# A change to a kernel

A Trainium2 kernel in raw Bass. Each change is traced through the code before it is run; then its result is given, and at the end why.

## The inputs

From the reference program:

~~~python
kernel_name = 'mk_cond_resid_d1_seqx_r2_7e819d'
_drawn_inputs = setup_inputs
def setup_inputs(seed: int=0):
    np.random.seed(seed)
    _w = jnp.asarray
    def _rec_inputs():
        import jax
        import jax.numpy as jnp
        _rk = jax.random.key(seed)
        x = -0.000125 + 0.9999 * jax.random.normal(jax.random.fold_in(_rk, 1), (8, 512, 512), jnp.float32)
        _lenS = 512 - jax.random.randint(jax.random.fold_in(_rk, 7), (8,), 0, max(1, 512 // 4) + 1, jnp.int32)
        _lenS2 = 512 - jax.random.randint(jax.random.fold_in(_rk, 8), (8,), 0, max(1, 512 // 4) + 1, jnp.int32)
        cond_1024 = -0.00493535 + 1.00056 * jax.random.normal(jax.random.fold_in(_rk, 11), (8, 512), jnp.float32)
        return (x, cond_1024)
    x, cond_1024 = _rec_inputs()
    def _L0_cond_setup():
        import jax, jax.numpy as jnp
        import numpy as np
        import math
        N, T, D, H = (64, 256, 512, 512)
        def lstm_forward(x, h0, Wx, Wh, b):
            Hd = h0.shape[1]
            xW = jnp.einsum('ntd,dg->ntg', x, Wx) + b
            c0 = jnp.zeros_like(h0)
            def step(carry, xw_t):
                prev_h, prev_c = carry
                a = xw_t + prev_h @ Wh
                i = jax.nn.sigmoid(a[:, :Hd])
                f = jax.nn.sigmoid(a[:, Hd:2 * Hd])
                o = jax.nn.sigmoid(a[:, 2 * Hd:3 * Hd])
                g = jnp.tanh(a[:, 3 * Hd:])
                next_c = f * prev_c + i * g
                next_h = o * jnp.tanh(next_c)
                return ((next_h, next_c), next_h)
            (_, _), hs = jax.lax.scan(step, (h0, c0), jnp.swapaxes(xW, 0, 1))
            return jnp.swapaxes(hs, 0, 1)
        key = jax.random.key(seed)
        k1, k2, k3, k4 = jax.random.split(key, 4)
        x = jax.random.normal(k1, (N, T, D), dtype=jnp.float32)
        h0 = jax.random.normal(k2, (N, H), dtype=jnp.float32)
        Wx = jax.random.normal(k3, (D, 4 * H), dtype=jnp.float32) / math.sqrt(D)
        Wh = jax.random.normal(k4, (H, 4 * H), dtype=jnp.float32) / math.sqrt(H)
        b = jnp.zeros((4 * H,), dtype=jnp.float32)
        return {'x': x, 'h0': h0, 'Wx': Wx, 'Wh': Wh, 'b': b}
    _L0_cond_all = _L0_cond_setup()
    _L0_cond_in = {k: v for k, v in _L0_cond_all.items() if k in ('Wx', 'Wh', 'b')}
    del _L0_cond_all
    return {'x': x, 'cond_1024': cond_1024, 'L0_cond_Wx': _L0_cond_in['Wx'], 'L0_cond_Wh': _L0_cond_in['Wh'], 'L0_cond_b': _L0_cond_in['b']}
def setup_inputs(seed=0):
    import zlib
    import numpy as np
    out = dict(_drawn_inputs(seed))
    spreads = {'L0_cond_b': (0.0, 0.1)}
    factors = {}
    for name, (base, spread) in spreads.items():
        noise = np.random.default_rng([zlib.crc32(name.encode()), seed]).standard_normal(out[name].shape)
        drawn = base * np.exp(spread * noise) if base else spread * noise
        out[name] = jnp.asarray(drawn.astype(out[name].dtype))
    for name, factor in factors.items():
        out[name] = (out[name] * factor).astype(out[name].dtype)
    return out
~~~

## The kernel

This version passes the check below. Lines that stand in the diff are not repeated here, as marked.

~~~python
import concourse.bass as bass
from concourse import mybir
from contextlib import ExitStack
def lstm_residual_kernel(nc, x, h0, wx, wh, b, out):
    fp32, fp16, i32 = mybir.dt.float32, mybir.dt.float16, mybir.dt.int32
    ALU = mybir.AluOpType
    ACT = mybir.ActivationFunctionType
    AX = mybir.AxisListType
    ds = bass.ds
    P = 128
    N, T, D = x.shape
    H = wh.shape[0]
    K = H // P
    GATES = 4
    TILES = GATES * H // P
    CUTS = ((0, 1), (1, 3), (3, 4))
    CUT_TILE = (0, 4, 12)
    WIDTHS = tuple(e - f for f, e in CUTS)
    C = len(CUTS)
    ST = P // N
    BLOCKS = T // ST
    CHUNK_BLOCKS = 4
    CT = CHUNK_BLOCKS * ST
    CW = CT * N
    UNROLL = K
    GROUPS = ST // UNROLL
# ... lines 27 to 37 stand in the diff
    WH, WX, X, H0 = range(4)
    def cut_tiles(cut):
        return range(CUT_TILE[cut], CUT_TILE[cut] + GATES * WIDTHS[cut])
    def cut_raw(w, cut):
        return w.rearrange("p k (g c) -> p k g c", g=GATES)[:, :, :, CUTS[cut][0] * P:CUTS[cut][1] * P]
    def cut_columns(w, cut):
        tiles = cut_tiles(cut)
        return w[:, :, tiles[0] * P:(tiles[-1] + 1) * P].rearrange("p k (g c) -> p k g c", g=GATES)
    ctx = ExitStack()
    with ctx:
        def sb(name, shape, dt):
            return ctx.enter_context(nc.sbuf_tensor(name, shape, dt))
        def pb(name, shape, dt):
            return ctx.enter_context(nc.psum_tensor(name, shape, dt))
        def sem(name):
            return ctx.enter_context(nc.semaphore(name))
        wh_parts = sb("wh_parts", [P, 2, K, TILES * P], fp16)
        wh_hi, wh_lo = wh_parts[:, 0, :, :], wh_parts[:, 1, :, :]
        x_late = wh_parts[:, :, :, :].rearrange("p s k n -> p (s k n)").bitcast(fp32).rearrange("p (s d) -> p s d", d=D)
        wx_hi = sb("wx_hi", [P, K, TILES * P], fp16)
        wx_lo = sb("wx_lo", [P, K, TILES * P], fp16)
        proj = sb("proj", [P, RING, TILES, N], fp32)
        flat_proj = proj[:, :, :, :].rearrange("p t n b -> p (t n b)")
# ... lines 61 to 72 stand in the diff
        gates = [sb(f"gates{v}", [P, (GATES + 1) * GC[v]], fp32) for v in range(C)]
        summed = [sb(f"summed{v}", [P, GATES * GC[v]], fp32) for v in range(C)]
        products = [sb(f"products{v}", [P, 2 * GC[v]], fp32) for v in range(C)]
# ... lines 76 to 81 stand in the diff
        h0_rows = sb("h0_rows", [N, H], fp32)
        h0_parts = sb("h0_parts", [P, K, 2, N], fp16)
        h0_sum = sb("h0_sum", [P, TILES, N], fp32)
        most = sb("most", [P, 4], fp32)
        most_parts = sb("most_parts", [P, 2 + 2 * K], fp32)
        top = sb("top", [4, 1], fp32)
        top_diag = sb("top_diag", [4, 4], fp32)
        power = sb("power", [P, 4], fp32)
        scale = sb("scale", [P, 4], fp32)
        half_scale = sb("half_scale", [P, 4], fp32)
        unit = sb("unit", [P, 1], fp32)
        bias_unit = sb("bias_unit", [P, 1], fp32)
        bias_unit_half = sb("bias_unit_half", [P, 1], fp32)
        proj_tmp = sb("proj_tmp", [P, 2], fp32)
        proj_unit = sb("proj_unit", [P, 1], fp32)
        h0_unit = sb("h0_unit", [P, 1], fp32)
# ... lines 98 to 103 stand in the diff
            return rec[cut][:, 0:GATES * WIDTHS[cut] * COLS].rearrange("p (n s b) -> p n s b", s=COLS // N, b=N)[:, :, 0:2, :]
        XT_BANKS = (p_xt, p_out)
        PROJ_BANKS = (p_proj, p_out)
        s_wx_in = [sem(f"wx_in{k}") for k in range(K)]
        s_wh_in = [sem(f"wh_in{k}") for k in range(K)]
        s_small_in = sem("small_in")
        s_x_late = sem("x_late")
        s_x_in = sem("x_in")
        s_consts = sem("consts")
        s_small_t = sem("small_t")
        s_most = sem("most_done")
        s_dve = sem("dve_setup")
        s_most_t = sem("most_t")
        s_top = sem("top_ready")
        s_power = sem("power_psum")
        s_scales = sem("scales_ready")
        s_wx_hi = sem("wx_hi_ready")
        s_wh_hi = sem("wh_hi_ready")
        s_wx_split = sem("wx_split")
        s_wh_split = sem("wh_split")
# ... lines 124 to 133 stand in the diff
        s_rec = [sem(f"rec{v}") for v in range(C)]
        s_h = [sem(f"h{v}") for v in range(C)]
        s_summed = sem("summed_ready")
        s_gates = sem("gates_ready")
        s_products = sem("products_ready")
        s_cell = sem("cell_ready")
# ... lines 140 to 146 stand in the diff
        PROJ, XT, OUT = 1, 2, 4
        xt_end = BLOCKS - AHEAD
        proj_end = BLOCKS - CHUNK_BLOCKS
        SEGMENTS = [(0, 1, PROJ | XT), (1, xt_end, PROJ | XT | OUT),
                    (xt_end, proj_end, PROJ | OUT), (proj_end, BLOCKS, OUT)]
        block = ctx.enter_context(nc.Block())
        @block.sync
        def _(sp):
            for k in range(K):
                sp.dma_start(wx_raw[:, k, :], wx[k * P:(k + 1) * P, :]).then_inc(s_wx_in[k], 16)
            sp.dma_start(b_rows[:, :], b.rearrange("(n c) -> n c", c=P)).then_inc(s_small_in, 16)
            sp.dma_start(h0_rows[:, :], h0).then_inc(s_small_in, 16)
            for n in range(N):
                sp.dma_start(x_late[n * ST:(n + 1) * ST, :, :],
                             x[n, XRING * ST:, :].rearrange("(s t) d -> t s d", t=ST)).then_inc(s_x_late, 16)
            for n in range(N):
                sp.dma_start(x_rows[n * ST:(n + 1) * ST, :, :],
                             x[n, 0:XRING * ST, :].rearrange("(s t) d -> t s d", t=ST)).then_inc(s_x_in, 16 * 6)
# ... lines 165 to 171 stand in the diff
                                 ).then_inc(s_stored, 16)
            with sp.Fori(0, XRING) as blk:
                store(blk)
                for n in range(N):
                    sp.dma_start(x_rows[n * ST:(n + 1) * ST, ds(blk % XRING, 1), :].rearrange("p s d -> p (s d)"),
# ... lines 177 to 183 stand in the diff
            pool.wait_ge(s_consts, 1)
# ... lines 185 to 235 stand in the diff
                for i, (w, xt) in enumerate(((wx_hi, xt_hi), (wx_hi, xt_lo), (wx_lo, xt_hi))):
                    m = nc.tensor.matmul(bank[:, :], w[:, k, w_col], xt[:, k, x_col],
                                         start=(k == 0 and i == 0), stop=(k == K - 1 and i == 2))
                if k == K - 1:
                    m.then_inc(s_proj_psum, 1)
            def recur(cut, of, parts, first=0, end=None):
                for i, n in list(enumerate(cut_tiles(cut)))[first:end]:
                    for k in range(*CUTS[of]):
                        for w in (wh_hi, wh_lo):
                            m = nc.tensor.matmul(rec[cut][:, i * COLS:(i + 1) * COLS], w[:, k, n * P:(n + 1) * P],
                                                 parts[:, k, :, :].rearrange("p s b -> p (s b)")
# ... lines 247 to 253 stand in the diff
                t = nc.tensor.transpose(p_set[:, TILES + k * N:TILES + (k + 1) * N],
                                        h0_rows[:, k * P:(k + 1) * P], ident[0:N, 0:N])
            t.then_inc(s_small_t, 1)
            for bank in rec:
                for n in range(2):
                    m = nc.tensor.matmul(bank[:, n * P:(n + 1) * P], ident[:, :], ident[:, :],
                                         start=(n == 0), stop=True, skip_group_check=True)
            m.then_inc(s_bank_set, 1)
            pe.wait_ge(s_most, 1)
            nc.tensor.transpose(p_out[0:4, 0:P], most[:, :], ident[:, :]).then_inc(s_most_t, 1)
            pe.wait_ge(s_top, 1)
# ... lines 265 to 276 stand in the diff
            for cut in range(C):
                tiles = cut_tiles(cut)
                pe.wait_ge(s_wx_split, cut + 1)
                with pe.Fori(max(tiles[0], 2) // 2, min(tiles[-1] + 1, TILES - 2) // 2) as pair:
                    for i in range(2):
                        pe.wait_ge(s_proj, pair * 2 + i - 1)
                        project_tile(pair * 2 + i, i)
            pe.wait_ge(s_wh_split, 1)
            for n in range(TILES):
                for k in range(K):
                    for i, w in enumerate((wh_hi, wh_lo)):
                        m = nc.tensor.matmul(p_set[:, n * 2 * N:(n + 1) * 2 * N], w[:, k, n * P:(n + 1) * P],
                                             h0_parts[:, k, :, :].rearrange("p s b -> p (s b)"),
                                             start=(k == 0 and i == 0), stop=(k == K - 1 and i == 1))
            m.then_inc(s_h0_prod, 1)
# ... lines 292 to 298 stand in the diff
                    with pe.Fori(0, GROUPS) as group:
                        step0 = pe.snap(blk * ST + group * UNROLL)
                        for u in range(UNROLL):
                            h_in = h_parts[(u + 1) % 2]
                            pe.wait_ge(s_h[0], step0 + u + 1)
                            recur(0, 0, h_in)
                            pe.wait_ge(s_seeded, step0 + u + 1)
                            recur(1, 0, h_in)
                            pe.wait_ge(s_h[1], step0 + u + 1)
                            recur(0, 1, h_in)
                            recur(1, 1, h_in, 0, K)
                            pe.wait_ge(s_h[2], step0 + u + 1)
                            recur(0, 2, h_in).then_inc(s_rec[0], 1)
                            recur(1, 1, h_in, K, 2 * K)
                            recur(1, 2, h_in).then_inc(s_rec[1], 1)
                            for of in range(C):
# ... lines 315 to 333 stand in the diff
                for g0, g1, by in ((0, 3, half_scale), (3, 4, scale)):
                    a = nc.scalar.activation(cut_columns(wx_hi, cut)[:, :, g0:g1, :], cut_raw(wx_raw, cut)[:, :, g0:g1, :],
# ... lines 336 to 345 stand in the diff
                nc.scalar.activation(to.rearrange("p (q t) n b -> p q t (n b)", t=ST),
                                     bank[:, :].rearrange("p (q b t) -> p q t b", b=N, t=ST),
                                     ACT.Identity, scale=proj_unit[:, 0:1],
                                     bias=b_scaled[:, ds(tile % TILES, 1)]).then_inc(s_proj, 1)
            def seed(cut, step):
                tiles = cut_tiles(cut)
                return nc.scalar.activation(
                    rec_parts(cut), proj[:, ds(step % RING, 1), tiles[0]:tiles[-1] + 1, :].rearrange("p t n b -> p (t n) b")
                    .unsqueeze(2).broadcast_to([P, len(tiles), 2, N]), ACT.Copy)
            act.wait_ge(s_scales, 1)
            for blk in range(XT_RING):
                x_high(blk, XT_BANKS[blk % 2])
            for cut in range(C):
                high_parts(cut)
            act.wait_ge(s_wx_split, C)
            with act.Fori(0, TILES // 2) as pair:
                for i in range(2):
# ... lines 363 to 369 stand in the diff
            seed(2, 0)
            seed(1, 0).then_inc(s_seeded, 1)
            unit_reg = act.alloc_register("unit")
            act.reg_load(unit_reg, unit[0:1, 0:1].bitcast(i32))
            def tanh_gates(cut, turn):
                act.wait_ge(s_summed, turn)
                nc.scalar.activation(gates[cut][:, 0:GATES * GC[cut]], summed[cut][:, :], ACT.Tanh,
                                     scale=unit_reg).then_inc(s_gates, 1)
            def tanh_cell(cut, turn):
# ... lines 379 to 388 stand in the diff
                        step0 = act.snap(blk * ST + group * UNROLL)
                        for u in range(UNROLL):
                            step = step0 + u
                            turns = [step * C + cut + 1 for cut in range(C)]
                            tanh_gates(0, turns[0])
                            if u == UNROLL - 1 and parts & PROJ:
                                act.wait_ge(s_proj, ((step0 + UNROLL) // CT + 1) * TILES)
                            seed(0, step + 1)
                            tanh_cell(0, turns[0])
                            tanh_gates(1, turns[1])
                            seed(1, step + 1).then_inc(s_seeded, 1)
                            tanh_cell(1, turns[1])
# ... lines 401 to 411 stand in the diff
            def chain(instruction):
                chained[0] += 1
                instruction.then_inc(s_dve, 1)
                dve.wait_ge(s_dve, chained[0])
            def low_parts(raw, hi, lo, which, cut):
                for g in range(GATES):
                    by = scale if g == GATES - 1 else half_scale
                    i = nc.vector.scalar_tensor_tensor(cut_columns(lo, cut)[:, :, g, :], cut_raw(raw, cut)[:, :, g, :],
                                                       by[:, which:which + 1], cut_columns(hi, cut)[:, :, g, :],
# ... lines 421 to 436 stand in the diff
                nc.vector.memset(h_parts[1][:, CUTS[cut][0]:CUTS[cut][1], :, :], 0.0).then_inc(s_h[cut], 1)
            def most_of(to, of, axis):
                return nc.vector.tensor_reduce(to, of, axis=axis, op=ALU.max, apply_absolute_value=True)
            for k in range(K):
                dve.wait_ge(s_wx_in[k], 16)
                most_of(most_parts[:, 2 + k:3 + k], wx_raw[:, k, :], AX.X)
            dve.wait_ge(s_small_t, 1)
            most_of(most[:, H0:H0 + 1], p_set[:, TILES:TILES + K * N], AX.X)
            dve.wait_ge(s_x_late, 16 * N)
            most_of(most_parts[:, 1:2], x_late, AX.XY)
            dve.wait_ge(s_x_in, 16 * N * 6)
            most_of(most_parts[:, 0:1], x_rows[:, :, :], AX.XY)
            for k in range(K):
                dve.wait_ge(s_wh_in[k], 16)
                i = most_of(most_parts[:, 2 + K + k:3 + K + k], wh_raw[:, k, :], AX.X)
            chain(i)
            for which, lo, hi in ((X, 0, 2), (WX, 2, 2 + K), (WH, 2 + K, 2 + 2 * K)):
                i = nc.vector.tensor_reduce(most[:, which:which + 1], most_parts[:, lo:hi], axis=AX.X, op=ALU.max)
            i.then_inc(s_most, 1)
            dve.wait_ge(s_most_t, 1)
            chain(nc.vector.tensor_reduce(top[:, :], p_out[0:4, 0:P], axis=AX.X, op=ALU.max))
            chain(nc.vector.tensor_scalar(top[:, :], top[:, :], LEAST, None, ALU.max))
            chain(nc.vector.tensor_scalar(top[:, :].bitcast(i32), top[:, :].bitcast(i32), (255 << 23), None, ALU.bitwise_and))
            nc.vector.tensor_scalar(top_diag[:, :], ident[0:4, 0:4], top[:, 0:1], None, ALU.mult).then_inc(s_top, 1)
            dve.wait_ge(s_power, 1)
            chain(nc.vector.tensor_copy(power[:, :], p_out[:, P:P + 4]))
            chain(nc.vector.tensor_scalar(scale[:, :].bitcast(i32), power[:, :].bitcast(i32), -1.0,
                                          float((2 * BIAS + TOP_EXP) * ONE_EXPONENT), ALU.mult, ALU.add))
            nc.vector.tensor_scalar(half_scale[:, :], scale[:, :], 0.5, None, ALU.mult)
            nc.vector.tensor_scalar(unit[:, :], power[:, WH:WH + 1], 2.0 ** -(TOP_EXP + H_EXP), None, ALU.mult)
            chain(nc.vector.tensor_scalar(bias_unit[:, :], scale[:, WH:WH + 1], 2.0 ** (H_EXP - 1), None, ALU.mult))
            nc.vector.tensor_scalar(bias_unit_half[:, :], bias_unit[:, :], 0.5, None, ALU.mult)
            nc.vector.tensor_scalar(h0_unit[:, :], power[:, H0:H0 + 1], 2.0 ** (H_EXP - 1 - TOP_EXP), None, ALU.mult)
            chain(nc.vector.tensor_scalar(proj_tmp[:, 0:1], bias_unit[:, :], 2.0 ** (-2 * TOP_EXP), None, ALU.mult))
            chain(nc.vector.tensor_tensor(proj_tmp[:, 1:2], proj_tmp[:, 0:1], power[:, X:X + 1], ALU.mult))
            chain(nc.vector.tensor_tensor(proj_unit[:, :], proj_tmp[:, 1:2], power[:, WX:WX + 1], ALU.mult))
            for cut, (first, end) in enumerate(CUTS):
                b_t = p_set[:, 0:TILES].rearrange("p (g s) -> p g s", g=GATES)[:, :, first:end]
                tiles = cut_tiles(cut)
                to = b_scaled[:, tiles[0]:tiles[-1] + 1].rearrange("p (g s) -> p g s", g=GATES)
                nc.vector.tensor_scalar(to[:, 0:3, :], b_t[:, 0:3, :], bias_unit_half[:, 0:1], None, ALU.mult)
                nc.vector.tensor_scalar(to[:, 3:4, :], b_t[:, 3:4, :], bias_unit[:, 0:1], None, ALU.mult)
            h0_t = p_set[:, TILES:TILES + K * N].rearrange("p (k b) -> p k b", k=K)
            chain(nc.vector.tensor_scalar(h0_parts[:, :, 0, :], h0_t, scale[:, H0:H0 + 1], None, ALU.mult))
            nc.vector.scalar_tensor_tensor(h0_parts[:, :, 1, :], h0_t, scale[:, H0:H0 + 1], h0_parts[:, :, 0, :],
                                           ALU.mult, ALU.subtract)
            nc.vector.tensor_copy(proj_tmp[:, 0:1], proj_tmp[:, 1:2]).then_inc(s_scales, 1)
            for blk in range(XT_RING):
                x_low(blk, XT_BANKS[blk % 2])
            for cut in range(C):
                dve.wait_ge(s_wx_hi, cut + 1)
                low_parts(wx_raw, wx_hi, wx_lo, WX, cut).then_inc(s_wx_split, 1)
            dve.wait_ge(s_wh_hi, 1)
            for cut in range(C):
                i = low_parts(wh_raw, wh_hi, wh_lo, WH, cut)
            i.then_inc(s_wh_split, 1)
            dve.wait_ge(s_h0_prod, 1)
            chain(nc.vector.tensor_reduce(h0_sum[:, :, :], p_set[:, 0:TILES * 2 * N].rearrange("p (n s b) -> p n b s", s=2, b=N),
                                          axis=AX.X, op=ALU.add))
# ... lines 496 to 502 stand in the diff
                                        rec_parts(cut).rearrange("p n s b -> p n b s"),
                                        axis=AX.X, op=ALU.add).then_inc(s_summed, 1)
            def cell_products(cut, turn):
                gate, c = gates[cut], GC[cut]
                dve.wait_ge(s_gates, turn)
                nc.vector.scalar_tensor_tensor(products[cut][:, :], gate[:, 0:2 * c], 1.0, gate[:, 3 * c:5 * c],
                                               ALU.add, ALU.mult).then_inc(s_products, 1)
            def scale_o(cut):
                nc.vector.tensor_scalar(o_scaled[cut][:, :], gates[cut][:, 2 * GC[cut]:3 * GC[cut]], 1.0, 2.0 ** (H_EXP - 1),
                                        ALU.add, ALU.mult)
            def new_cell(cut, turn):
                c = GC[cut]
                dve.wait_ge(s_products, turn)
                nc.vector.scalar_tensor_tensor(gates[cut][:, 4 * c:5 * c], products[cut][:, c:2 * c], 0.5,
# ... lines 517 to 523 stand in the diff
                tanh3 = tanh_c[cut][:, :].rearrange("p (s b) -> p s b", b=N)
                dve.wait_ge(s_tanh_c, turn)
                nc.vector.tensor_tensor(high, o3, tanh3, ALU.mult)
                nc.vector.tensor_tensor(whole, o3, tanh3, ALU.mult).then_inc(s_h_made, 1)
            def split_h(cut, u, turn):
                whole, high, low = h_views(cut, u)
                dve.wait_ge(s_h_made, turn)
                nc.vector.tensor_tensor(low, whole, high, ALU.subtract).then_inc(s_h[cut], 1)
            for first, end, parts in SEGMENTS:
                with dve.Fori(first, end) as blk:
                    with dve.Fori(0, GROUPS) as group:
                        step0 = dve.snap(blk * ST + group * UNROLL)
                        for u in range(UNROLL):
                            step = step0 + u
                            turns = [step * C + cut + 1 for cut in range(C)]
                            sum_gates(0, step)
                            cell_products(0, turns[0])
                            scale_o(0)
                            new_cell(0, turns[0])
                            sum_gates(1, step)
                            new_h(0, u, turns[0])
                            cell_products(1, turns[1])
                            split_h(0, u, turns[0])
                            scale_o(1)
                            new_cell(1, turns[1])
                            sum_gates(2, step)
                            new_h(1, u, turns[1])
                            cell_products(2, turns[2])
                            scale_o(2)
                            split_h(1, u, turns[1])
# ... lines 554 to 566 stand in the diff
    import numpy as _np
    import concourse.bacc as _bacc
    from concourse import mybir as _mybir
    from concourse.bass_utils import run_bass_kernel_spmd as _run
    nc = _bacc.Bacc("TRN2", target_bir_lowering=False, num_devices=1)
    arrays, args = {}, []
    for name in _INS:
        a = _np.ascontiguousarray(inputs[name])
        arrays[f"in_{name}_dram"] = a
        args.append(nc.dram_tensor(f"in_{name}_dram", a.shape, _mybir.dt.from_np(a.dtype), kind="ExternalInput").ap())
    for i, (shape, dtype) in enumerate(_OUTS):
        dt = _mybir.dt.from_np(_np.dtype(dtype))
        args.append(nc.dram_tensor(f"out_{i}_dram", shape, dt, kind="ExternalOutput").ap())
    lstm_residual_kernel(nc, *args)
    r = _run(nc, [arrays], core_ids=[0])
    got = tuple(r.results[0][f"out_{i}_dram"] for i in range(len(_OUTS)))
    return got[0]
~~~

## The check

Each version is built for the chip and then run in the instruction-level simulator with its race detector on. The run must end, and the outputs must be finite and agree with the reference within bounds. A version can fail by a data race, a semaphore race, a deadlock, NaN or inf, wrong values, a read of memory that it has not written, or a refusal by the build. The simulator fills memory that was never written with NaN and refuses most reads of bytes that still belong to an earlier tile. The race detector takes semaphore waits and drains, with what follows from them, as order. Queue order serves between TensorE's matmuls and transposes, except in the row-tile case below; on another engine it does not order a compute instruction's write after an earlier compute instruction's read, whatever the distance. It also counts as data races, when nothing orders them, two engines on one PSUM bank and 32-partition quadrant, reads included; two matmuls from different row tiles of one tiling mode into one bank and quadrant; and two Pool instructions in which different Q7 cores both read or both write the same 16 partitions, the cores being counted from each operand's start partition. A wait on an engine's compute instruction covers its earlier compute instructions. Most reads of SBUF or PSUM bytes last written under another tensor's name are refused, padding included.

## Change 1, to the kernel above

~~~diff
--- before.py
+++ after.py
@@ -27,11 +27,12 @@
     RING = 2 * CT
     XRING = 16
     XT_RING = 2 * CHUNK_BLOCKS
-    HRING = 4
-    AHEAD = 2 * CHUNK_BLOCKS + 1
+    HRING = 2
+    AHEAD = XT_RING
+    PIECES = K
     FIRST_TILES = TILES + 1
     COLS = 2 * 2 * N
-    assert K == 4 and D == H and ST * N == P and CW == 512 and XRING * 2 == BLOCKS
+    assert K == 4 and GROUPS == PIECES and D == H and ST * N == P and CW == 512 and XRING * 2 == BLOCKS
     H_EXP, TOP_EXP, LEAST = 14, 14, 2.0 ** -60
     ONE_EXPONENT = 1 << 23
     BIAS = 127
@@ -61,12 +62,12 @@
         wx_raw = flat_proj[:, 0:K * TILES * P].rearrange("p (k n) -> p k n", k=K)
         wh_raw = flat_proj[:, K * TILES * P:2 * K * TILES * P].rearrange("p (k n) -> p k n", k=K)
         x_rows = sb("x_rows", [P, XRING, D], fp32)
-        x_stage = sb("x_stage", [P, D], fp32)
+        x_scaled = sb("x_scaled", [P, D], fp32)
+        x_parts = sb("x_parts", [P, 2, D], fp16)
         xt_hi = sb("xt_hi", [P, K, XT_RING * P], fp16)
         xt_lo = sb("xt_lo", [P, K, XT_RING * P], fp16)
-        h_hist = sb("h_hist", [P, HRING * ST, K, N], fp32)
-        h_now = [sb(f"h_now{u}", [P, K, N], fp32) for u in range(UNROLL)]
-        h_stage = sb("h_stage", [P, K, P], fp32)
+        h_hist = sb("h_hist", [P, HRING, K, 2, N, ST], fp16)
+        h_now = [sb(f"h_now{i}", [P, K, N], fp32) for i in range(2)]
         out_rows = sb("out_rows", [P, 2, D], fp32)
         h_parts = [sb(f"h_parts{i}", [P, K, 2, N], fp16) for i in range(2)]
         GC = [width * N for width in WIDTHS]
@@ -76,6 +77,7 @@
         o_scaled = [sb(f"o_scaled{v}", [P, GC[v]], fp32) for v in range(C)]
         tanh_c = [sb(f"tanh_c{v}", [P, GC[v]], fp32) for v in range(C)]
         ident = sb("ident", [P, P], fp32)
+        ident16 = sb("ident16", [P, P], fp16)
         ones = sb("ones", [GATES, P], fp32)
         b_rows = sb("b_rows", [TILES, P], fp32)
         b_scaled = sb("b_scaled", [P, TILES], fp32)
@@ -98,6 +100,7 @@
         rec = [pb(f"rec{v}", [P, 512], fp32) for v in range(C)]
         p_proj = pb("p_proj", [P, CW], fp32)
         p_xt = pb("p_xt", [P, K * P], fp32)
+        p_xt_low = pb("p_xt_low", [P, P], fp32)
         p_out = pb("p_out", [P, K * P], fp32)
         p_set = pb("p_set", [P, 512], fp32)
         def rec_parts(cut):
@@ -124,10 +127,12 @@
         s_h0_prod = sem("h0_prod")
         s_h0_added = sem("h0_added")
         s_bank_set = sem("bank_bits_set")
-        s_x_staged = sem("x_staged")
+        s_x_scaled = sem("x_scaled")
+        s_x_high = sem("x_high_part")
+        s_x_parts = sem("x_parts_ready")
         s_xt_psum = sem("xt_psum")
         s_xt_hi = sem("xt_hi_ready")
-        s_xt = sem("xt_ready")
+        s_xt = sem("xt_lo_ready")
         s_proj_psum = sem("proj_psum")
         s_proj = sem("proj_ready")
         s_seeded = sem("seeded")
@@ -140,7 +145,6 @@
         s_tanh_c = sem("tanh_c_ready")
         s_h_made = sem("h_made")
         s_h_kept = sem("h_kept")
-        s_h_staged = sem("h_staged")
         s_out_psum = sem("out_psum")
         s_out_rows = sem("out_rows_ready")
         s_stored = sem("stored")
@@ -165,7 +169,7 @@
             for k in range(K):
                 sp.dma_start(wh_raw[:, k, :], wh[k * P:(k + 1) * P, :]).then_inc(s_wh_in[k], 16)
             def store(blk):
-                sp.wait_ge(s_out_rows, blk + 1)
+                sp.wait_ge(s_out_rows, (blk + 1) * PIECES + 1)
                 for n in range(N):
                     sp.dma_start(out[n, ds(blk * ST, ST), :],
                                  out_rows[n * ST:(n + 1) * ST, ds(blk % 2, 1), :].rearrange("p s d -> p (s d)")
@@ -177,7 +181,7 @@
                                  x[n, ds((blk + XRING) * ST, ST), :]).then_inc(s_x_in, 16)
             with sp.Fori(XRING, BLOCKS) as blk:
                 store(blk)
-            sp.wait_ge(s_stored, 16 * N * BLOCKS)
+            sp.wait_ge(s_stored, 16 * N * BLOCKS + 1)
         @block.gpsimd
         def _(pool):
             nc.gpsimd.memset(ident[:, :], 0.0).then_inc(s_consts, 1)
@@ -185,51 +189,46 @@
             nc.gpsimd.affine_select(out=ident[:, :], in_=ident[:, :], compare_op=ALU.not_equal, fill=1.0,
                                     base=0, pattern=[[-1, P]], channel_multiplier=1).then_inc(s_consts, 1)
             nc.gpsimd.memset(ones[:, :], 1.0).then_inc(s_consts, 1)
-            def stage_x(blk):
-                nc.gpsimd.tensor_copy(x_stage[:, :], x_rows[:, ds(blk % XRING, 1), :].rearrange("p s d -> p (s d)")
-                                      ).then_inc(s_x_staged, 1)
-            def stage_h(at):
-                nc.gpsimd.tensor_copy(h_stage[:, :, :].rearrange("p k (b t) -> p k b t", t=ST),
-                                      h_hist[:, ds(at, ST), :, :].rearrange("p t k b -> p k b t")).then_inc(s_h_staged, 1)
+            pool.wait_ge(s_consts, 3)
+            nc.gpsimd.tensor_copy(ident16[:, :], ident[:, :]).then_inc(s_consts, 1)
+            def split_x(blk):
+                nc.gpsimd.tensor_tensor(x_scaled[:, :], x_rows[:, ds(blk % XRING, 1), :].rearrange("p s d -> p (s d)"),
+                                        scale[:, X:X + 1].broadcast_to([P, D]), ALU.mult).then_inc(s_x_scaled, 1)
+                pool.wait_ge(s_xt_psum, blk * PIECES)
+                pool.wait_ge(s_x_scaled, blk - XT_RING + 1)
+                nc.gpsimd.tensor_tensor(x_parts[:, 0, :], x_scaled[:, :], x_scaled[:, :], ALU.max).then_inc(s_x_high, 1)
+                pool.wait_ge(s_x_high, blk - XT_RING + 1)
+                nc.gpsimd.tensor_tensor(x_parts[:, 1, :], x_scaled[:, :], x_parts[:, 0, :], ALU.subtract
+                                        ).then_inc(s_x_parts, 1)
             pool.wait_ge(s_scales, 1)
             for cut in range(C):
                 for g0, g1, by in ((0, 3, half_scale), (3, 4, scale)):
                     i = nc.gpsimd.tensor_scalar(cut_columns(wh_hi, cut)[:, :, g0:g1, :], cut_raw(wh_raw, cut)[:, :, g0:g1, :],
                                                 by[:, WH:WH + 1], None, ALU.mult)
             i.then_inc(s_wh_hi, 1)
-            stage_x(XT_RING)
-            for first, end, parts in SEGMENTS:
-                if not parts & (XT | OUT):
-                    continue
-                with pool.Fori(first, end) as blk:
-                    if parts & XT:
-                        pool.wait_ge(s_xt_psum, blk + AHEAD)
-                        if first:
-                            pool.wait_ge(s_x_in, 16 * N * blk)
-                        stage_x(blk + AHEAD)
-                    if parts & OUT:
-                        pool.wait_ge(s_h_kept, blk * ST)
-                        pool.wait_ge(s_out_psum, blk - 1)
-                        stage_h(((blk + HRING - 1) % HRING) * ST)
-            pool.wait_ge(s_h_kept, T)
-            pool.wait_ge(s_out_psum, BLOCKS - 1)
-            stage_h((BLOCKS - 1) % HRING * ST)
+            with pool.Fori(XT_RING, XRING) as blk:
+                split_x(blk)
+            with pool.Fori(XRING, BLOCKS) as blk:
+                pool.wait_ge(s_x_in, 16 * N * (blk - XRING + 7))
+                split_x(blk)
         @block.tensor
         def _(pe):
             def transpose_x(bank, rows):
                 for k in range(K):
                     t = nc.tensor.transpose(bank[:, k * P:(k + 1) * P], rows[:, k * P:(k + 1) * P], ident[:, :])
+                t.then_inc(s_xt_psum, PIECES)
+            def transpose_x_piece(blk, k):
+                pe.wait_ge(s_x_parts, blk - XT_RING + 1)
+                pe.wait_ge(s_xt_hi, blk * PIECES + k)
+                pe.wait_ge(s_xt, blk * PIECES + k)
+                for part, bank in enumerate((p_xt, p_xt_low)):
+                    t = nc.tensor.matmul(bank[:, 0:P], x_parts[:, part, ds(k * P, P)], ident16[:, :], start=True, stop=True)
                 t.then_inc(s_xt_psum, 1)
-            def transpose_staged_x(blk):
-                pe.wait_ge(s_x_staged, blk - XT_RING + 1)
-                pe.wait_ge(s_xt, blk)
-                transpose_x(p_xt, x_stage)
-            def transpose_h(count):
-                pe.wait_ge(s_h_staged, count + 1)
-                pe.wait_ge(s_out_rows, count)
-                for k in range(K):
-                    t = nc.tensor.transpose(p_out[:, k * P:(k + 1) * P], h_stage[:, k, :], ident[:, :])
-                t.then_inc(s_out_psum, 1)
+            def transpose_h(blk, k, to):
+                for part in range(2):
+                    rows = h_hist[:, ds(blk % HRING, 1), ds(k, 1), part, :, :].rearrange("p r k b t -> p (r k b t)")
+                    t = nc.tensor.matmul(to, rows, ident16[:, :], start=(part == 0), stop=(part == 1))
+                return t
             def project(tile, k, bank=p_proj):
                 w_col = ds((tile % TILES) * P, P)
                 x_col = ds(((tile // TILES) % 2) * CW, CW)
@@ -247,7 +246,7 @@
                                                  .unsqueeze(1).broadcast_to([P, COLS // (2 * N), 2 * N]),
                                                  start=False, stop=True, skip_group_check=True)
                 return m
-            pe.wait_ge(s_consts, 3)
+            pe.wait_ge(s_consts, 4)
             pe.wait_ge(s_small_in, 32)
             nc.tensor.transpose(p_set[:, 0:TILES], b_rows[:, :], ident[0:TILES, 0:TILES])
             for k in range(K):
@@ -265,12 +264,12 @@
             nc.tensor.matmul(p_out[:, P:P + 4], ones[:, :], top_diag[:, :], start=True, stop=True).then_inc(s_power, 1)
             pe.wait_ge(s_x_in, 16 * N * 6)
             for blk in range(XT_RING):
-                pe.wait_ge(s_scales, 1) if blk < 2 else pe.wait_ge(s_xt, blk - 1)
+                pe.wait_ge(s_scales, 1) if blk < 2 else pe.wait_ge(s_xt, (blk - 1) * PIECES)
                 transpose_x(XT_BANKS[blk % 2], x_rows[:, blk, :])
             def project_tile(tile, i):
                 for k in range(K):
                     project(tile, k, PROJ_BANKS[i])
-            pe.wait_ge(s_xt, XT_RING)
+            pe.wait_ge(s_xt, XT_RING * PIECES)
             pe.wait_ge(s_wx_split, 1)
             for i in range(2):
                 project_tile(i, i)
@@ -292,7 +291,6 @@
             for tile in range(TILES - 2, TILES + 1):
                 pe.wait_ge(s_proj, tile - 1)
                 project_tile(tile, tile % 2)
-            transpose_staged_x(XT_RING)
             pe.wait_ge(s_seeded, 1)
             for first, end, parts in SEGMENTS:
                 with pe.Fori(first, end) as blk:
@@ -315,19 +313,27 @@
                                 m = recur(2, of, h_in)
                             m.then_inc(s_rec[2], 1)
                             if parts & PROJ:
-                                if u == 0 and parts & XT:
-                                    pe.wait_ge(s_xt, ((blk * GROUPS + group + FIRST_TILES) // TILES + 1) * CHUNK_BLOCKS)
-                                if u == 0 and not parts & XT:
-                                    pe.wait_ge(s_xt, BLOCKS)
                                 tile = blk * GROUPS + group + FIRST_TILES
+                                if parts & XT:
+                                    needed = tile // TILES * TILES + (CHUNK_BLOCKS - 1) * PIECES + u + 1
+                                else:
+                                    needed = BLOCKS * PIECES
+                                pe.wait_ge(s_xt_hi, needed)
+                                pe.wait_ge(s_xt, needed)
                                 if u == 0:
                                     pe.wait_ge(s_proj, tile)
                                 project(tile, u)
-                    if parts & XT:
-                        transpose_staged_x(blk + AHEAD)
-                    if parts & OUT:
-                        transpose_h(blk - 1)
-            transpose_h(BLOCKS - 1)
+                            if u == 0 and parts & XT:
+                                transpose_x_piece(blk + AHEAD, group)
+                            if u == 1 and parts & OUT:
+                                pe.wait_ge(s_h_kept, blk * ST)
+                                pe.wait_ge(s_out_rows, (blk - 1) * PIECES + group + 1)
+                                transpose_h(blk - 1, group, p_out[:, 0:P]).then_inc(s_out_psum, 1)
+            pe.wait_ge(s_h_kept, T)
+            pe.wait_ge(s_out_rows, (BLOCKS - 1) * PIECES + 1)
+            for k in range(PIECES):
+                t = transpose_h(BLOCKS - 1, k, p_out[:, k * P:(k + 1) * P])
+            t.then_inc(s_out_psum, 1)
         @block.scalar
         def _(act):
             def high_parts(cut):
@@ -336,10 +342,10 @@
                                              ACT.Copy, scale=by[:, WX:WX + 1])
                 a.then_inc(s_wx_hi, 1)
             def x_high(blk, bank=p_xt):
-                act.wait_ge(s_xt_psum, blk + 1)
+                act.wait_ge(s_xt_psum, (blk + 1) * PIECES)
                 nc.scalar.activation(xt_hi[:, :, ds((blk % XT_RING) * P, P)],
                                      bank[:, :].rearrange("p (k c) -> p k c", k=K),
-                                     ACT.Copy, scale=scale[:, X:X + 1]).then_inc(s_xt_hi, 1)
+                                     ACT.Copy, scale=scale[:, X:X + 1]).then_inc(s_xt_hi, PIECES)
             def keep_projection(tile, bank=p_proj):
                 act.wait_ge(s_proj_psum, tile + 1)
                 to = proj[:, ds(((tile // TILES) % 2) * CT, CT), ds(tile % TILES, 1), :]
@@ -363,7 +369,6 @@
                     keep_projection(pair * 2 + i, PROJ_BANKS[i])
             act.wait_ge(s_wh_split, 1)
             keep_projection(TILES, PROJ_BANKS[0])
-            x_high(XT_RING)
             act.wait_ge(s_bank_set, 1)
             act.wait_ge(s_h0_added, 1)
             seed(0, 0)
@@ -379,10 +384,14 @@
                 act.wait_ge(s_cell, turn)
                 nc.scalar.activation(tanh_c[cut][:, :], gates[cut][:, GATES * GC[cut]:], ACT.Tanh,
                                      scale=0.5).then_inc(s_tanh_c, 1)
-            def keep_h(step, u, turn):
-                act.wait_ge(s_h_made, turn)
-                nc.scalar.activation(h_hist[:, ds(step % (HRING * ST), 1), :, :].rearrange("p t k b -> p (t k b)"),
-                                     h_now[u][:, :, :].rearrange("p k b -> p (k b)"), ACT.Copy).then_inc(s_h_kept, 1)
+            def keep_h(blk, t, u):
+                act.wait_ge(s_h[C - 1], blk * ST + t + 2)
+                nc.scalar.activation(h_hist[:, ds(blk % HRING, 1), :, :, :, ds(t, 1)].rearrange("p r k s b t -> p (r k s b t)"),
+                                     h_parts[u % 2][:, :, :, :].rearrange("p k s b -> p (k s b)"), ACT.Copy).then_inc(s_h_kept, 1)
+            def keep_x_piece(blk, k):
+                act.wait_ge(s_xt_psum, blk * PIECES + k + 1)
+                nc.scalar.activation(xt_hi[:, ds(k, 1), ds((blk % XT_RING) * P, P)].rearrange("p k c -> p (k c)"),
+                                     p_xt[:, 0:P], ACT.Copy).then_inc(s_xt_hi, 1)
             for first, end, parts in SEGMENTS:
                 with act.Fori(first, end) as blk:
                     with act.Fori(0, GROUPS) as group:
@@ -401,11 +410,11 @@
                             tanh_gates(2, turns[2])
                             seed(2, step + 1)
                             tanh_cell(2, turns[2])
-                            keep_h(step, u, turns[2])
-                        if parts & PROJ:
-                            keep_projection(blk * GROUPS + group + FIRST_TILES)
-                    if parts & XT:
-                        x_high(blk + AHEAD)
+                            if u == 0 and parts & XT:
+                                keep_x_piece(blk + AHEAD, group)
+                            if u == UNROLL - 1 and parts & PROJ:
+                                keep_projection(blk * GROUPS + group + FIRST_TILES)
+                            keep_h(blk, group * UNROLL + u, u)
         @block.vector
         def _(dve):
             chained = [0]
@@ -421,16 +430,22 @@
                                                        ALU.mult, ALU.subtract)
                 return i
             def x_low(blk, bank=p_xt):
-                dve.wait_ge(s_xt_hi, blk + 1)
+                dve.wait_ge(s_xt_hi, (blk + 1) * PIECES)
                 nc.vector.scalar_tensor_tensor(xt_lo[:, :, ds((blk % XT_RING) * P, P)],
                                                bank[:, :].rearrange("p (k c) -> p k c", k=K), scale[:, X:X + 1],
                                                xt_hi[:, :, ds((blk % XT_RING) * P, P)],
-                                               ALU.mult, ALU.subtract).then_inc(s_xt, 1)
-            def add_x(blk):
-                dve.wait_ge(s_out_psum, blk + 1)
-                nc.vector.scalar_tensor_tensor(out_rows[:, ds(blk % 2, 1), :].rearrange("p s d -> p (s d)"), p_out[:, :],
-                                               2.0 ** -H_EXP, x_rows[:, ds(blk % XRING, 1), :].rearrange("p s d -> p (s d)"),
-                                               ALU.mult, ALU.add).then_inc(s_out_rows, 1)
+                                               ALU.mult, ALU.subtract).then_inc(s_xt, PIECES)
+            def keep_x_piece(blk, k):
+                dve.wait_ge(s_xt_psum, blk * PIECES + k + 1)
+                nc.vector.tensor_copy(xt_lo[:, ds(k, 1), ds((blk % XT_RING) * P, P)].rearrange("p k c -> p (k c)"),
+                                      p_xt_low[:, :]).then_inc(s_xt, 1)
+            def add_x(blk, columns, h):
+                return nc.vector.scalar_tensor_tensor(out_rows[:, ds(blk % 2, 1), columns].rearrange("p s d -> p (s d)"), h,
+                                                      2.0 ** -H_EXP,
+                                                      x_rows[:, ds(blk % XRING, 1), columns].rearrange("p s d -> p (s d)"),
+                                                      ALU.mult, ALU.add)
+            nc.vector.memset(h0_sum[:, :, :], 0.0).then_inc(s_stored, 1)
+            nc.vector.memset(h0_sum[:, :, :], 0.0).then_inc(s_out_rows, 1)
             for cut in range(C):
                 nc.vector.memset(gates[cut][:, GATES * GC[cut]:], 0.0)
             for cut in range(C):
@@ -496,7 +511,6 @@
             dve.wait_ge(s_proj, TILES)
             nc.vector.scalar_tensor_tensor(proj[:, 0, :, :], h0_sum[:, :, :], h0_unit[:, 0:1], proj[:, 0, :, :],
                                            ALU.mult, ALU.add).then_inc(s_h0_added, 1)
-            x_low(XT_RING)
             def sum_gates(cut, step):
                 dve.wait_ge(s_rec[cut], step + 1)
                 nc.vector.tensor_reduce(summed[cut][:, :].rearrange("p (n b) -> p n b", b=N),
@@ -517,7 +531,7 @@
                                                products[cut][:, 0:c], ALU.mult, ALU.add).then_inc(s_cell, 1)
             def h_views(cut, u):
                 slices = slice(*CUTS[cut])
-                return h_now[u][:, slices, :], h_parts[u % 2][:, slices, 0, :], h_parts[u % 2][:, slices, 1, :]
+                return h_now[u % 2][:, slices, :], h_parts[u % 2][:, slices, 0, :], h_parts[u % 2][:, slices, 1, :]
             def new_h(cut, u, turn):
                 whole, high, low = h_views(cut, u)
                 o3 = o_scaled[cut][:, :].rearrange("p (s b) -> p s b", b=N)
@@ -554,13 +568,15 @@
                             new_cell(2, turns[2])
                             new_h(2, u, turns[2])
                             split_h(2, u, turns[2])
-                    if parts & XT:
-                        x_low(blk + AHEAD)
-                    if parts & OUT:
-                        dve.wait_ge(s_stored, 16 * N * (blk - 1))
-                        add_x(blk - 1)
-            dve.wait_ge(s_stored, 16 * N * (BLOCKS - 1))
-            add_x(BLOCKS - 1)
+                            if u == 0 and parts & XT:
+                                keep_x_piece(blk + AHEAD, group)
+                            if u == 1 and parts & OUT:
+                                dve.wait_ge(s_out_psum, (blk - 1) * PIECES + group + 1)
+                                dve.wait_ge(s_stored, 16 * N * (blk - 1) + 1)
+                                add_x(blk - 1, ds(group * P, P), p_out[:, 0:P]).then_inc(s_out_rows, 1)
+            dve.wait_ge(s_out_psum, (BLOCKS - 1) * PIECES + 1)
+            dve.wait_ge(s_stored, 16 * N * (BLOCKS - 1) + 1)
+            add_x(BLOCKS - 1, slice(0, D), p_out[:, :]).then_inc(s_out_rows, PIECES)
 _INS = ["x", "cond_1024", "L0_cond_Wx", "L0_cond_Wh", "L0_cond_b"]
 _OUTS = [((8, 512, 512), "float32")]
 def kernel(**inputs):
~~~

### Trace

1. The diff in order.
 - Constants: HRING 4→2, AHEAD 9→8, PIECES=4.
 - SBUF: `x_stage` gives way to `x_scaled` (fp32) and `x_parts` (fp16). `h_hist` becomes fp16 parts, `h_now` shrinks to 2, `h_stage` goes, `ident16` is added.
 - PSUM: `p_xt_low` is added.
 - Semaphores: `s_x_scaled`, `s_x_high` and `s_x_parts` replace `s_x_staged`; `s_h_staged` goes. `s_xt_psum`, `s_xt_hi`, `s_xt` and `s_out_rows` now count pieces; `s_out_rows` and `s_stored` carry an extra 1.
 - SP: `store` and the final wait are recounted.
 - Pool: `split_x` replaces `stage_x` and `stage_h`.
 - PE: per-piece transposes by matmul against `ident16`.
 - ACT: `keep_h` copies `h_parts`; `keep_x_piece` is added.
 - DVE: `keep_x_piece`, `add_x` by columns, two memsets of `h0_sum`.

2. Constants: N=8, T=512, ST=16, BLOCKS=32, GROUPS=4, XT_RING=8, XRING=16. Then xt_end=24 and proj_end=28, and the segments are (0,1), (1,24), (24,28), (28,32). SBUF shrinks: `h_hist` falls from 8192 to 2·4·2·8·16·2 = 4096 bytes and `h_stage` (2048) goes, against 2048 for `x_parts` and 256 for `ident16`. PSUM tensors: three `rec`, `p_proj`, `p_xt`, `p_xt_low`, `p_out`, `p_set`, eight for eight banks. Whether the allocator starts each on a bank is not in the printed lines.

3. Do the piece counts meet? Preloaded blocks 0..7 give `s_xt_psum` = `s_xt_hi` = `s_xt` = 32. At blk=0, group=0, u=0 PE calls `transpose_x_piece(8, 0)`: it waits `s_x_parts` ≥ 1, `s_xt_hi` ≥ 32, `s_xt` ≥ 32. ACT then waits `s_xt_psum` ≥ 33, as does DVE. For projections, tile 17 needs 16+12+u+1 ≤ 32, already there. At blk=3, group=3, tile 32 needs 45+u; after this group's u=0 piece the total is 48, and u=3 needs 48. Before that piece it is 47, and u=0 needs 45. At blk ≥ 24 the need is 128 = 32+24·4. No cycle there.

4. Slot reuse of `xt_hi`/`xt_lo`: at blk=4, block 12 goes to slot 4, part of chunk 1, whose last tile 31 was projected at blk=3, group=2. The ACT and DVE writes wait on `s_xt_psum`, raised by PE after those matmuls. Ordered.

5. Output counts. DVE's memset leaves `s_out_rows` = 1 and `s_stored` = 1. At blk=1, group=0, PE waits `s_out_rows` ≥ 1 and `s_h_kept` ≥ 16, and fills `p_out[:, 0:P]`. DVE waits `s_out_psum` ≥ 1 and `s_stored` ≥ 1, then adds. After group 3 `s_out_rows` is 5 and `store(0)` passes at (0+1)·4+1 = 5. At blk=2 DVE waits `s_stored` ≥ 129, exactly one store. In the tail PE waits `s_out_rows` ≥ 125 = 1+31·4, and the last `add_x` adds 4, giving 129 = 32·4+1. The Trainium skill's DMA rules advise a dedicated DMA semaphore that is 0 at first use; here it is 1. The one early increment comes before any store, since `store` waits for DVE's later `s_out_rows` increments, so its count is unambiguous.

6. `h_hist` and `h_parts`. ACT's `keep_h` waits `s_h[2]` ≥ blk·16+t+2; step 0 gives 2, since the initial memset gave 1. DVE rewrites `h_parts[u % 2]` two steps later, after `s_tanh_c` of that step, raised by an ACT instruction behind `keep_h`; a wait covers earlier ones. `h_hist` slot blk%2 is rewritten at blk+2, after PE's transposes in blk+1 that fed `s_out_psum`, DVE and later steps. `h_now[u % 2]` is read by `split_h` before `s_h`, then rewritten after a `s_rec` that needs that `s_h`. Closed.

7. Loads for `split_x`: block 16+j waits 16·N·(j+7). The first batch gives 16·6·N and each later load 16·N, so load j ends at 16·N·(j+7). The number agrees.

8. Pool hazards in `split_x`. Each trip issues three instructions:
 - A: `x_scaled` ← `x_rows`·scale, `.then_inc(s_x_scaled, 1)`.
 - Waits `s_xt_psum` ≥ blk·4 and `s_x_scaled` ≥ blk−7; then B: `x_parts[:, 0, :]` ← max of `x_scaled`, `.then_inc(s_x_high, 1)`.
 - Wait `s_x_high` ≥ blk−7; then Cc: `x_parts[:, 1, :]` ← `x_scaled` − `x_parts[:, 0, :]`, `.then_inc(s_x_parts, 1)`.

 Is B(9) ordered behind Cc(8)'s read of `x_parts`? It waits `s_xt_psum` ≥ 36, which needs PE's pieces of block 8, and these waited `s_x_parts` ≥ 1. Closed.

 Is A(9)'s write of `x_scaled` ordered behind Cc(8)'s read of `x_scaled`? Trips 8 to 15 run in `with pool.Fori(XT_RING, XRING) as blk:` with nothing but `split_x(blk)`. Between Cc(8) and A(9) no wait stands. The last wait Pool executed is `s_x_high` ≥ 1, which covers B(8) but not Cc(8). The `s_xt_psum` ≥ 36 wait that would imply Cc(8) complete comes only after A(9). `s_x_parts` is waited by PE alone. So A(9) writes all 2048 bytes per partition while Cc(8)'s read is unconfirmed.

9. Could anything else order it? Both run on Pool, but the stated check says that queue order on an engine other than TensorE does not order a write after an earlier read, whatever the distance. For trips from 16 on, the `s_x_in` wait comes from load j, issued after `store(j)` and `add_x(j)` in iteration j+1; that does not imply Cc(15+j). The buffer is single, so no rotation separates the trips. The pair recurs on each trip from blk=9, independent of timing: the finding is an unordered write after read on `x_scaled`.

10. Remaining: `ident16` is built after `s_consts` ≥ 3 and PE waits 4. The Pool operands are all SBUF. `p_xt_low` is written by PE and read by DVE under `s_xt_psum`; PE returns after `s_xt`. The two `h0_sum` memsets write one range back to back with no wait, a second doubtful pair but of writes.

11. Weighing: the counting closes and no cycle appears. The `x_scaled` overwrite is unordered on every schedule and met from the second trip of Pool's first loop, early in the run. The values themselves would probably come out right, so the race detector's report is expected to be the first failure.

Verdict before the run: it fails with a data race (chance of passing: 9 in 100).

### Result

The version was refused by the build.

~~~text
AssertionError: tensor_tensor on nc.gpsimd: max with in0 dt.float32, in1 dt.float32 and out dt.float16 has no Pool-engine datapath: with a floating-point out the Pool engine runs only pow, or add, subtract and mult on floating-point inputs (neuron-cc: NCC_IBIR766 "the Pool engine only supports pow/add/subtract/mult for float TensorTensor", or NCC_IXCG966 / NCC_IXCG083 when in0 is a 32- or 64-bit integer); use nc.vector.tensor_tensor
  line 596, in kernel: lstm_residual_kernel(nc, *args)
  line 185, in lstm_residual_kernel: @block.gpsimd
  line 210, in _: split_x(blk)
  line 199, in split_x: nc.gpsimd.tensor_tensor(x_parts[:, 0, :], x_scaled[:, :], x_scaled[:, :], ALU.max).then_inc(s_x_high, 1)
~~~

## Trying a fix

The build refuses line 199 in `split_x`: on Pool, `max` with two fp32 inputs and an fp16 output has no datapath; a floating-point output admits only pow, add, subtract and mult. The change added this `ALU.max` of `x_scaled` with itself merely to round to fp16. A repair needs an allowed Pool cast; `tensor_copy`, already accepted for `ident16`, gives one and leaves VectorE's queue alone. The mult and subtract beside it are permitted.

The refusal hid step 8's race, which is mended too: each trip must wait for the previous `s_x_parts` before overwriting `x_scaled`, 0 at block 8 and 1 at block 9. Step 10's two `h0_sum` memsets overlap without a wait, so each gets its own tile.

~~~diff
--- before.py
+++ after.py
@@ -193,9 +193,10 @@
             nc.gpsimd.tensor_copy(ident16[:, :], ident[:, :]).then_inc(s_consts, 1)
             def split_x(blk):
+                pool.wait_ge(s_x_parts, blk - XT_RING)
                 nc.gpsimd.tensor_tensor(x_scaled[:, :], x_rows[:, ds(blk % XRING, 1), :].rearrange("p s d -> p (s d)"),
                                         scale[:, X:X + 1].broadcast_to([P, D]), ALU.mult).then_inc(s_x_scaled, 1)
                 pool.wait_ge(s_xt_psum, blk * PIECES)
                 pool.wait_ge(s_x_scaled, blk - XT_RING + 1)
-                nc.gpsimd.tensor_tensor(x_parts[:, 0, :], x_scaled[:, :], x_scaled[:, :], ALU.max).then_inc(s_x_high, 1)
+                nc.gpsimd.tensor_copy(x_parts[:, 0, :], x_scaled[:, :]).then_inc(s_x_high, 1)
                 pool.wait_ge(s_x_high, blk - XT_RING + 1)
                 nc.gpsimd.tensor_tensor(x_parts[:, 1, :], x_scaled[:, :], x_parts[:, 0, :], ALU.subtract
@@ -445,6 +446,6 @@
                                                       x_rows[:, ds(blk % XRING, 1), columns].rearrange("p s d -> p (s d)"),
                                                       ALU.mult, ALU.add)
-            nc.vector.memset(h0_sum[:, :, :], 0.0).then_inc(s_stored, 1)
-            nc.vector.memset(h0_sum[:, :, :], 0.0).then_inc(s_out_rows, 1)
+            nc.vector.memset(h0_sum[:, 0:1, :], 0.0).then_inc(s_stored, 1)
+            nc.vector.memset(h0_sum[:, 1:2, :], 0.0).then_inc(s_out_rows, 1)
             for cut in range(C):
                 nc.vector.memset(gates[cut][:, GATES * GC[cut]:], 0.0)
~~~

The cast uses a form the build accepted a few lines earlier, and the subtraction still forms the remainder from the rounded value. The new wait asks only for the preceding trip's last Pool instruction, so it cannot form a cycle, and no count changes. The remaining risks are later build refusals in access patterns such as `keep_h`, and the engine's increment of `s_stored` beside DMA increments. The traced counts favour passing. Chance of passing: 72 in 100.

The patched version passed the check.

The run confirms that the build accepts the cast on Pool and that the patched version meets the whole check, though it was not run on a chip. The patch cures the refusal. It gives up any overlap of one trip's subtract with the next trip's multiply. "each trip must wait for the previous `s_x_parts`" is too strong: moving the `s_xt_psum` wait ahead of the multiply would order the pair too. "A repair needs an allowed Pool cast" is too strong as well: the message itself points to `nc.vector.tensor_tensor`. Neither the added `s_x_parts` wait nor the split memsets were tested alone.

## Why change 1 failed

The rule is the builder's: with a floating-point out, Pool's `tensor_tensor` runs only pow, or add, subtract and mult on floating-point inputs. It applies while the kernel is traced, so no semaphore or buffer order is examined. Before the change, `stage_x` was a plain `tensor_copy` to fp32, and the rounding of x to fp16 was ScalarE's, in `x_high`; Pool needed no float `max`.

On a chip. The build refuses this version, so no program exists and nothing reaches a chip.

The trace in hindsight. Step 10 stopped short: "The Pool operands are all SBUF." is true, but it tests memory only. Step 8 had written the operation out, "`x_parts[:, 0, :]` ← max of `x_scaled`", and went straight to ordering without asking whether Pool has a float `max`. The printed line held the engine and the operation, and the `sb` lines of the diff gave the dtypes. The missing fact was the builder's rule.

Steps 8 and 9 are supported by the check's stated rule: no wait that covers the subtract stood between its read of `x_scaled` and the next trip's write. The patched version closes it with a wait on `s_x_parts`. The failing version never reached the race detector, so no report of that pair was seen.

Step 10 also left the two `h0_sum` memsets as a doubtful pair of writes; the patched version gives each its own tile. Whether they would have been reported is not shown by any run.

Step 5 is too mild where it says that the rules "advise" a DMA semaphore that is 0 at first use: the Trainium skill's page "DMA: Bandwidth & Descriptors" says that it must be. The patched version still has `s_stored` at 1 before the first store, and its pass in the simulator does not show that a chip allows this.

Step 11 ranked a simulator finding first without checking whether the build would accept each new instruction. Its expectation that a race report would be the first failure was false, and the verdict, right that the version fails, named the wrong kind of failure.

To carry over. When a change adds a `tensor_tensor` on Pool, check its ALU operation together with input and output dtypes against what the build accepts there (for a floating-point out: pow, or add, subtract and mult on floating-point inputs) before tracing any order.
